# A change to a kernel

A Trainium2 kernel in raw Bass. Each change is traced through the code before it is run; then its result is given, and at the end why.

## The inputs

The reference program's inputs, by name, type and shape:

~~~text
dense_ctx: float32 [1024, 16]
ids: int32 [1024, 32]
tbl_0: float32 [12500, 32]
tbl_1: float32 [1000, 32]
tbl_2: float32 [1250, 32]
tbl_3: float32 [125000, 32]
tbl_4: float32 [1250, 32]
tbl_5: float32 [125000, 32]
tbl_6: float32 [1000, 32]
tbl_7: float32 [12500, 32]
tbl_8: float32 [125000, 32]
tbl_9: float32 [1250, 32]
tbl_10: float32 [12500, 32]
tbl_11: float32 [1250, 32]
tbl_12: float32 [1000, 32]
tbl_13: float32 [1250, 32]
tbl_14: float32 [1000, 32]
tbl_15: float32 [125000, 32]
tbl_16: float32 [1250, 32]
tbl_17: float32 [1250, 32]
tbl_18: float32 [1250, 32]
tbl_19: float32 [12500, 32]
tbl_20: float32 [1000, 32]
tbl_21: float32 [1000, 32]
tbl_22: float32 [1250, 32]
tbl_23: float32 [1000, 32]
tbl_24: float32 [1250, 32]
tbl_25: float32 [1000, 32]
tbl_26: float32 [125000, 32]
tbl_27: float32 [1250, 32]
tbl_28: float32 [125000, 32]
tbl_29: float32 [12500, 32]
tbl_30: float32 [1250, 32]
tbl_31: float32 [12500, 32]
W_top1: float32 [272, 512]
b_top1: float32 [512]
W_top2: float32 [512, 256]
b_top2: float32 [256]
W_top3: float32 [256, 1]
L0_rec_filter_0: float32 [1, 1024, 128]
L0_rec_filter_1: float32 [1, 4096, 128]
~~~

## The kernel

This version passes the check below. Lines that stand in the diff are not repeated here, as marked.

~~~python
import concourse.bass as bass
from concourse import mybir
from contextlib import ExitStack
F32 = mybir.dt.float32
F32R = mybir.dt.float32r
U32 = mybir.dt.uint32
ALU = mybir.AluOpType
ACT = mybir.ActivationFunctionType
AX = mybir.AxisListType
P = 128
BATCH, FIELDS, DIM = 1024, 32, 32
TILES = BATCH // P
N1, N2 = 128, 128
DENSE = 16
HID1, HID2 = 512, 256
STEPS = 4
GROUPS = TILES * DIM // STEPS
GROUPS_PER_TILE = DIM // STEPS
# ... lines 19 to 35 stand in the diff
def flat(g):
    return g[0] * 2 + g[1]
def is_first(g):
    return isinstance(g[0], int) and flat(g) == 0
def tile_of(group, most=TILES - 1):
    tile = group >> 3
# ... lines 42 to 47 stand in the diff
        def sb(name, shape, dt=F32):
            return ctx.enter_context(nc.sbuf_tensor(name, shape, dt))
        def pb(name):
            return ctx.enter_context(nc.psum_tensor(name, [P, 512], F32))
        def sem(name):
            return ctx.enter_context(nc.semaphore(name))
        ids_sb = sb("ids_sb", [P, TILES, FIELDS], mybir.dt.int32)
        index = sb("index", [P, 2, FIELDS], mybir.dt.int32)
        emb = sb("emb", [P, 2, FIELDS, DIM])
        emb_d = emb[:, :, :, :].rearrange("p t f d -> p t d f")
# ... lines 58 to 80 stand in the diff
        wt3 = sb("wt3", [P, HID2 // P])
        bt1 = sb("bt1", [P, HID1 // P])
# ... lines 83 to 92 stand in the diff
        gv_ps = [pb(f"gv_ps{i}") for i in range(RING_V)]
        tail_ps = [zt_ps, c_ps, *gs_ps, *gv_ps]
        ids_in = sem("ids_in")
        w0_in = sem("w0_in")
        w1_in = sem("w1_in")
        mlp_in = sem("mlp_in")
        out_done = sem("out_done")
        ident_ready = sem("ident_ready")
        index_ready = sem("index_ready")
        gathered = sem("gathered")
        w0_zeroed = sem("w0_zeroed")
        w0_summed = sem("w0_summed")
        w0_hi_ready = sem("w0_hi_ready")
        w0_ready = sem("w0_ready")
        w1_hi_ready = sem("w1_hi_ready")
        w1_ready = sem("w1_ready")
        xe_ready = sem("xe_ready")
        xs_ready = sem("xs_ready")
        z_ready = sem("z_ready")
        zt_ready = sem("zt_ready")
        z_hi_ready = sem("z_hi_ready")
        z_lo_ready = sem("z_lo_ready")
        chunk_done = sem("chunk_done")
        p_hi_ready = sem("p_hi_ready")
        p_lo_ready = sem("p_lo_ready")
        sum1_done = sem("sum1_done")
        gs_ready = sem("gs_ready")
# ... lines 120 to 130 stand in the diff
        h1_ready = sem("h1_ready")
        m2_done = sem("m2_done")
        h2_ready = sem("h2_ready")
        m3_done = sem("m3_done")
        y_ready = sem("y_ready")
        PAIRS_LOOPED = GROUPS // 2 - 1
        block = ctx.enter_context(nc.Block())
# ... lines 138 to 152 stand in the diff
            sp.dma_start(wt1[:, 0:2, :], w_top1[0:2 * P, :].rearrange("(a p) n -> p a n", p=P)).then_inc(mlp_in, 16)
            sp.dma_start(wt1[0:DENSE, 2, :], w_top1[2 * P:2 * P + DENSE, :]).then_inc(mlp_in, 16)
            sp.dma_start(wt2[:, :, :], w_top2.rearrange("(a p) n -> p a n", p=P)).then_inc(mlp_in, 16)
            sp.dma_start(wt3[:, :], w_top3).then_inc(mlp_in, 16)
            sp.dma_start(bt1[:, :], b_top1).then_inc(mlp_in, 16)
            sp.dma_start(bt2[:, :], b_top2).then_inc(mlp_in, 16)
            sp.wait_ge(y_ready, 2)
            sp.dma_start(out.rearrange("b n -> n b"), y_sb[:, :]).then_inc(out_done, 16)
            sp.wait_ge(out_done, 16)
        MLP_IN = 7 * 16
        @block.gpsimd
        def _(pool):
            def take_index(tile, buf, after):
                if after is not None:
                    pool.wait_ge(gathered, after)
                pool.tensor_copy(index[:, buf, :], ids_sb[:, bass.ds(tile, 1), :].rearrange("p a f -> p (a f)"))\
                    .then_inc(index_ready, 1)
            def gather(field, buf):
                pool.indirect_dma_start(
# ... lines 172 to 193 stand in the diff
                    for gt in range(GROUPS_PER_TILE):
                        if more and gt == 0:
                            tile = pair * 2 + odd
# ... lines 197 to 209 stand in the diff
            for field in range(FIELDS):
                gather(field, 0)
            pool.memset(ident[:, :], 0.0).then_inc(ident_ready, 1)
# ... lines 213 to 229 stand in the diff
                act.wait_ge(gathered, tile_of(flat(g)) * (FIELDS * 16) + FIELDS * 16)
            def copy_xe(g):
                tile, d = tile_of(flat(g)), (flat(g) & (GROUPS_PER_TILE - 1)) * STEPS
                src = emb_d[:, bass.ds(tile & 1, 1), bass.ds(d, STEPS), :].rearrange("p a d f -> p (a d) f")
                act.activation(xe[:, :, 0:FIELDS], src, ACT.Copy).then_inc(xe_ready, 1)
                act.activation(xe[:, :, FIELDS:XE], src[:, :, 0:XE - FIELDS], ACT.Copy).then_inc(xe_ready, 1)
            def copy_xs(g, buf):
                tile, d = tile_of(flat(g)), (flat(g) & (GROUPS_PER_TILE - 1)) * STEPS
# ... lines 238 to 259 stand in the diff
                nxt, par = later(g, 1), g[1]
                act.wait_ge(xs_ready, count(1, g, 0))
                for s in range(SLOTS):
                    if prepare and s == XE_SLOT:
                        act.wait_ge(z_ready, count(1, nxt, 0))
# ... lines 265 to 278 stand in the diff
                        copy_xs(nxt, 1 - par)
            act.wait_ge(w0_summed, 1)
            act.activation(w0_hi[:, :, :], w0_sum[:, :, :], ACT.Copy).then_inc(w0_hi_ready, 1)
            act.wait_ge(w1_in, 16)
            act.activation(w1_hi[:, :], w1_sb, ACT.Copy).then_inc(w1_hi_ready, 1)
            zero = (0, 0)
            wait_xe(zero)
            copy_xe(zero)
            copy_xs(zero, 0)
            act.wait_ge(z_ready, 1)
            copy_xe((0, 1))
            for k in range(CHUNKS):
                high(zero, k, k % 2)
            relu_high(zero, 0)
            act.wait_ge(w1_ready, 1)
            with act.Fori(0, PAIRS_LOOPED) as pair:
                for par in range(2):
                    period((pair, par), True, True)
            period((PAIRS_LOOPED, 0), True, False)
            period((PAIRS_LOOPED, 1), False, False)
            act.wait_ge(t_ready, 4)
            for a in range(2):
                act.activation(h0[:, 1, a * 512:(a + 1) * 512], tail_ps[a][:, :], ACT.Copy).then_inc(h0_ready, 1)
                act.activation(h0[0:DENSE, 2, a * 512:(a + 1) * 512], tail_ps[2 + a][0:DENSE, :], ACT.Copy)\
                    .then_inc(h0_ready, 1)
            for o in range(HID1 // P):
                for a in range(2):
                    act.wait_ge(m1_done, o * 2 + a + 1)
                    act.activation(h1[:, o, a * 512:(a + 1) * 512], tail_ps[4 + (o * 2 + a) % 4][:, :], ACT.Relu,
                                   bias=bt1[:, o:o + 1]).then_inc(h1_ready, 1)
            for o in range(HID2 // P):
                for a in range(2):
                    act.wait_ge(m2_done, o * 2 + a + 1)
                    act.activation(h2[:, o, a * 512:(a + 1) * 512], tail_ps[o * 2 + a][:, :], ACT.Relu,
                                   bias=bt2[:, o:o + 1]).then_inc(h2_ready, 1)
            for a in range(2):
                act.wait_ge(m3_done, a + 1)
# ... lines 316 to 332 stand in the diff
                                         in1=p_hi[:, buf, :].bitcast(F32), op0=ALU.max, op1=ALU.subtract)\
                    .then_inc(p_lo_ready, 1)
                if not (is_first(g)):
                    dve.wait_ge(sum1_done, count(1, g, -1))
# ... lines 337 to 375 stand in the diff
                            if s == LO_SLOT[k]:
# ... lines 377 to 430 stand in the diff
        @block.tensor
        def _(pe):
            def transpose_chunk(g, k):
                if k == 0:
# ... lines 435 to 459 stand in the diff
                pe.matmul(to, hi, w_lo, start=False, stop=False)
                pe.matmul(to, lo, w_hi, start=False, stop=True).then_inc(ready, 1)
            def period(g, layer1):
                nxt, par = later(g, 1), g[1]
                pe.wait_ge(p_lo_ready, count(1, g, 0))
                for s in range(SLOTS):
                    if layer1:
                        for k in range(CHUNKS):
                            if s == M_SLOT[k]:
                                multiply_chunk(nxt, k, ((1 - par) * CHUNKS + k) % 2)
                            if s == T_SLOT[k]:
                                transpose_chunk(nxt, k)
                    g_bank(g, s)
            pe.wait_ge(ident_ready, 2)
            for k in range(CHUNKS):
                transpose_chunk((0, 0), k)
                if k == 0:
                    pe.wait_ge(w0_ready, 1)
                multiply_chunk((0, 0), k, k % 2)
            pe.wait_ge(w1_ready, 1)
            with pe.Fori(0, PAIRS_LOOPED) as pair:
                for par in range(2):
# ... lines 482 to 493 stand in the diff
                                        ident[:, :])
                last.then_inc(t_ready, 1)
            pe.wait_ge(h0_ready, 5)
            for o in range(HID1 // P):
                for a in range(2):
                    i = o * 2 + a
                    if i >= 4:
                        pe.wait_ge(h1_ready, i - 3)
                    cols = slice(a * 512, (a + 1) * 512)
                    to = tail_ps[4 + i % 4][:, :]
                    pe.matmul(to, wt1[:, 0, o * P:(o + 1) * P], h0[:, 0, cols], start=True, stop=False)
                    pe.matmul(to, wt1[:, 1, o * P:(o + 1) * P], h0[:, 1, cols], start=False, stop=False)
                    pe.matmul(to, wt1[0:DENSE, 2, o * P:(o + 1) * P], h0[0:DENSE, 2, cols], start=False, stop=True)\
                        .then_inc(m1_done, 1)
            pe.wait_ge(h1_ready, 8)
            for o in range(HID2 // P):
                for a in range(2):
                    for k in range(HID1 // P):
                        last = pe.matmul(tail_ps[o * 2 + a][:, :], wt2[:, k, o * P:(o + 1) * P],
                                         h1[:, k, a * 512:(a + 1) * 512], start=(k == 0), stop=(k == HID1 // P - 1))
                    last.then_inc(m2_done, 1)
            pe.wait_ge(h2_ready, 4)
            for a in range(2):
                for k in range(HID2 // P):
                    last = pe.matmul(tail_ps[4 + a][0:1, :], wt3[:, k:k + 1], h2[:, k, a * 512:(a + 1) * 512],
                                     start=(k == 0), stop=(k == HID2 // P - 1))
                last.then_inc(m3_done, 1)
def kernel(**inputs):
    import numpy as np
    import concourse.bacc as bacc
    from concourse.bass_utils import run_bass_kernel_spmd
    nc = bacc.Bacc("TRN2", target_bir_lowering=False, num_devices=1)
    arrays = {}
    def dram(name, a):
        a = np.ascontiguousarray(a)
        arrays[name] = a
        return nc.dram_tensor(name, a.shape, mybir.dt.from_np(a.dtype), kind="ExternalInput").ap()
    w0 = np.asarray(inputs["L0_rec_filter_0"])[0]
    pairs = [(h, (h + k) % FIELDS) for k in range(OFFSETS) for h in range(FIELDS)][:PAIRS]
    ids = dram("ids", inputs["ids"])
    dense = dram("dense_ctx", inputs["dense_ctx"])
    tables = [dram(f"tbl_{f}", inputs[f"tbl_{f}"]) for f in range(FIELDS)]
    w_top1, w_top2 = dram("W_top1", inputs["W_top1"]), dram("W_top2", inputs["W_top2"])
    b_top1, b_top2, w_top3 = (
        dram(n, np.asarray(inputs[n]).reshape(-1, P).T) for n in ("b_top1", "b_top2", "W_top3"))
    w0_a = dram("w0_a", w0[np.array([h * FIELDS + m for h, m in pairs])])
    w0_b = dram("w0_b", w0[np.array([m * FIELDS + h for h, m in pairs])])
    w1 = dram("w1", np.asarray(inputs["L0_rec_filter_1"])[0])
    out = nc.dram_tensor("y", (BATCH, 1), F32, kind="ExternalOutput").ap()
    dlrm_tower(nc, ids, dense, tables, w_top1, b_top1, w_top2, b_top2, w_top3, w0_a, w0_b, w1, out)
    r = run_bass_kernel_spmd(nc, [arrays], core_ids=[0])
    return r.results[0]["y"]
~~~

## The check

Each version is built for the chip and then run in the instruction-level simulator with its race detector on. The run must end, and the outputs must be finite and agree with the reference within bounds. A version can fail by a data race, a semaphore race, a deadlock, NaN or inf, wrong values, a read of memory that it has not written, or a refusal by the build. The simulator fills memory that was never written with NaN and refuses most reads of bytes that still belong to an earlier tile. The race detector takes semaphore waits and drains, with what follows from them, as order. Queue order serves between TensorE's matmuls and transposes, except in the row-tile case below; on another engine it does not order a compute instruction's write after an earlier compute instruction's read, whatever the distance. It also counts as data races, when nothing orders them, two engines on one PSUM bank and 32-partition quadrant, reads included; two matmuls from different row tiles of one tiling mode into one bank and quadrant; and two Pool instructions in which different Q7 cores both read or both write the same 16 partitions, the cores being counted from each operand's start partition. A wait on an engine's compute instruction covers its earlier compute instructions. Most reads of SBUF or PSUM bytes last written under another tensor's name are refused, padding included.

## Change 1, to the kernel above

~~~diff
--- before.py
+++ after.py
@@ -19,17 +19,22 @@
 COLS = STEPS * P
 OFFSETS = FIELDS // 2 + 1
 PAIRS = FIELDS * (FIELDS // 2) + FIELDS // 2
-CHUNKS = -(-PAIRS // P)
-ZCOLS = CHUNKS * P
+FULL = FIELDS * (FIELDS // 2) // P
+CHUNKS = FULL + 1
+ORDER = [0, 1, 2, 4, 3]
+ZCOLS = FULL * P
 XE = FIELDS + FIELDS // 2
 BANKS = FIELDS * N2 // 512
 HPB = 512 // N2
 SLOTS = STEPS * BANKS
-HALF = SLOTS // 2
-HSTEP = BANKS // 2
+PATTERN = ["SVSSVSVS", "VSVSVSVS"] * (STEPS // 2)
+OWNER = "".join(PATTERN)
+S_BANKS, V_BANKS = OWNER.count("S"), OWNER.count("V")
+S_MOST = max(p.count("S") for p in PATTERN)
 RING_S, RING_V = 2, 4
 V_AHEAD = RING_V * HPB
-GATHERS_BY = [6, 6, 6, 6, 6, 2, 0, 0]
+TREE = [p.count("S") - 2 for p in PATTERN]
+GATHERS_BY = [5, 5, 5, 6, 6, 5, 0, 0]
 def count(per_group, g, event):
     pair, odd = g
     return pair * (2 * per_group) + (odd * per_group + event + 1)
@@ -42,6 +47,8 @@
     return tile if isinstance(tile, int) else tile.with_bounds(min_val=0, max_val=most)
 def later(g, n):
     return (g[0], g[1] + n)
+def own(s):
+    return OWNER[:s].count(OWNER[s]), OWNER[s - s % BANKS:s].count(OWNER[s])
 def dlrm_tower(nc, ids, dense, tables, w_top1, b_top1, w_top2, b_top2, w_top3, w0_a, w0_b, w1, out):
     ctx = ExitStack()
     with ctx:
@@ -58,23 +65,24 @@
         xe = sb("xe", [P, STEPS, XE])
         xs = sb("xs", [P, 2, STEPS, FIELDS])
         z = sb("z", [P, STEPS, ZCOLS])
+        z_far = sb("z_far", [P, STEPS * FIELDS])
         z_hi = sb("z_hi", [P, 2, COLS], F32R)
         z_lo = sb("z_lo", [P, 2, COLS], F32R)
-        w0_sb = sb("w0_sb", [P, 2, CHUNKS, N1])
-        w0_sum = sb("w0_sum", [P, CHUNKS, N1])
-        w0_hi = sb("w0_hi", [P, CHUNKS, N1], F32R)
-        w0_lo = sb("w0_lo", [P, CHUNKS, N1], F32R)
+        w0_sb = sb("w0_sb", [P, 2, FULL + STEPS, N1])
+        w0_sum = sb("w0_sum", [P, FULL + STEPS, N1])
+        w0_hi = sb("w0_hi", [P, FULL + STEPS, N1], F32R)
+        w0_lo = sb("w0_lo", [P, FULL + STEPS, N1], F32R)
         w1_hi = sb("w1_hi", [P, FIELDS * N2], F32R)
         w1_lo = sb("w1_lo", [P, FIELDS * N2], F32R)
         p_hi = sb("p_hi", [P, 2, COLS], F32R)
         p_lo = sb("p_lo", [P, 2, COLS], F32R)
-        scaled = sb("scaled", [P, 2, HSTEP * 512])
-        part_s = sb("part_s", [P, 2, N2])
-        part_v = sb("part_v", [P, 2, N2])
-        both_v = sb("both_v", [P, N2])
-        cur2 = sb("cur2", [P, N2])
+        scaled = sb("scaled", [P, 2, S_MOST * 512])
+        part_s = sb("part_s", [P, 2, STEPS, 2, N2])
+        part_v = sb("part_v", [P, 2, STEPS, 2, N2])
+        parts = sb("parts", [P, STEPS, 2, N2])
+        cur2 = sb("cur2", [P, STEPS, N2])
         sum1 = sb("sum1", [P, TILES, COLS])
-        sum2 = sb("sum2", [P, TILES + 1, N2])
+        sum2 = sb("sum2", [P, TILES + 1, STEPS * N2])
         ident = sb("ident", [P, P])
         wt1 = sb("wt1", [P, 3, HID1])
         wt2 = sb("wt2", [P, HID1 // P, HID2])
@@ -83,10 +91,12 @@
         bt2 = sb("bt2", [P, HID2 // P])
         dense_sb = sb("dense_sb", [P, TILES, DENSE])
         h0 = sb("h0", [P, 3, BATCH])
-        h1 = sb("h1", [P, HID1 // P, BATCH])
-        h2 = sb("h2", [P, HID2 // P, BATCH])
         y_sb = sb("y_sb", [1, BATCH])
-        w1_sb = scaled[:, :, :].rearrange("p a n -> p (a n)")
+        z2 = sb("z2", [P, TILES, N2])
+        flat_scaled = scaled[:, :, :].rearrange("p a n -> p (a n)")
+        w1_sb = flat_scaled[:, 0:FIELDS * N2]
+        h1 = flat_scaled[:, 0:HID1 // P * BATCH].rearrange("p (o b) -> p o b", b=BATCH)
+        h2 = z[:, :, :].rearrange("p c k -> p (c k)").rearrange("p (o b) -> p o b", b=BATCH)
         zt_ps = pb("zt_ps")
         c_ps = pb("c_ps")
         gs_ps = [pb(f"gs_ps{i}") for i in range(RING_S)]
@@ -120,11 +130,12 @@
         gv_ready = sem("gv_ready")
         gs_free = sem("gs_free")
         added = sem("added")
-        both_ready = sem("both_ready")
-        part_s_ready = sem("part_s_ready")
         tree = sem("tree")
+        folded = sem("folded")
+        parts_ready = sem("parts_ready")
         cur2_ready = sem("cur2_ready")
         sum2_done = sem("sum2_done")
+        z2_ready = sem("z2_ready")
         t_ready = sem("t_ready")
         h0_ready = sem("h0_ready")
         m1_done = sem("m1_done")
@@ -138,15 +149,16 @@
         @block.sync
         def _(sp):
             sp.dma_start(ids_sb[:, :, :], ids.rearrange("(t p) f -> p t f", p=P)).then_inc(ids_in, 16)
-            full = (CHUNKS - 1) * P
             sp.wait_ge(w0_zeroed, 1)
-            sp.dma_start(w0_sb[:, 0, 0:CHUNKS - 1, :],
-                         w0_a[0:full, :].rearrange("(c p) n -> p c n", p=P)).then_inc(w0_in, 16)
-            sp.dma_start(w0_sb[0:PAIRS - full, 0, CHUNKS - 1, :], w0_a[full:PAIRS, :]).then_inc(w0_in, 16)
+            sp.dma_start(w0_sb[:, 0, 0:FULL, :],
+                         w0_a[0:ZCOLS, :].rearrange("(c p) n -> p c n", p=P)).then_inc(w0_in, 16)
             sp.dma_start(w0_sb[FIELDS:P, 1, 0, :], w0_b[FIELDS:P, :]).then_inc(w0_in, 16)
-            sp.dma_start(w0_sb[:, 1, 1:CHUNKS - 1, :],
-                         w0_b[P:full, :].rearrange("(c p) n -> p c n", p=P)).then_inc(w0_in, 16)
-            sp.dma_start(w0_sb[0:PAIRS - full, 1, CHUNKS - 1, :], w0_b[full:PAIRS, :]).then_inc(w0_in, 16)
+            sp.dma_start(w0_sb[:, 1, 1:FULL, :],
+                         w0_b[P:ZCOLS, :].rearrange("(c p) n -> p c n", p=P)).then_inc(w0_in, 16)
+            for c in range(STEPS):
+                rows = slice(c * FIELDS, c * FIELDS + PAIRS - ZCOLS)
+                sp.dma_start(w0_sb[rows, 0, FULL + c, :], w0_a[ZCOLS:PAIRS, :]).then_inc(w0_in, 16)
+                sp.dma_start(w0_sb[rows, 1, FULL + c, :], w0_b[ZCOLS:PAIRS, :]).then_inc(w0_in, 16)
             sp.dma_start(w1_sb.rearrange("p (h n) -> p h n", n=N2),
                          w1.rearrange("(h m) n -> m h n", m=N1)).then_inc(w1_in, 16)
             sp.dma_start(dense_sb[:, :, :], dense.rearrange("(t p) k -> p t k", p=P)).then_inc(mlp_in, 16)
@@ -172,22 +184,25 @@
                     out=emb[:, buf, field, :], out_offset=None, in_=tables[field],
                     in_offset=bass.IndirectOffsetOnAxis(ap=index[:, buf, field:field + 1].bitcast(U32), axis=0),
                 ).then_inc(gathered, 16)
-            def add_up(pair, step):
-                n = pair * (2 * GROUPS_PER_TILE * STEPS) + step
-                buf = step % 2
-                pool.wait_ge(gs_free, n * HSTEP + HSTEP + RING_S)
-                pool.tensor_tensor(scaled[:, buf, 0:1024], scaled[:, buf, 0:1024], scaled[:, buf, 1024:2048],
-                                   ALU.add).then_inc(tree, 1)
-                pool.wait_ge(tree, n * 3 + 1)
-                pool.tensor_tensor(scaled[:, buf, 0:512], scaled[:, buf, 0:512], scaled[:, buf, 512:1024],
-                                   ALU.add).then_inc(tree, 1)
-                pool.wait_ge(tree, n * 3 + 2)
-                pool.tensor_tensor(scaled[:, buf, 0:256], scaled[:, buf, 0:256], scaled[:, buf, 256:512],
-                                   ALU.add).then_inc(tree, 1)
-                pool.wait_ge(tree, n * 3 + 3)
-                pool.wait_ge(cur2_ready, n + 1)
-                pool.tensor_tensor(part_s[:, buf, :], scaled[:, buf, 0:128], scaled[:, buf, 128:256],
-                                   ALU.add).then_inc(part_s_ready, 1)
+            def add_up(pair, group, c):
+                g = pair * (2 * GROUPS_PER_TILE) + group
+                buf, banks = scaled[:, c % 2, :], PATTERN[c].count("S")
+                here = g * S_BANKS + RING_S + sum(p.count("S") for p in PATTERN[:c])
+                done = g * sum(TREE) + sum(TREE[:c])
+                pool.wait_ge(gs_free, here + 4)
+                pool.tensor_tensor(buf[:, 0:1024], buf[:, 0:1024], buf[:, 1024:2048], ALU.add).then_inc(tree, 1)
+                pool.wait_ge(tree, done + 1)
+                pool.tensor_tensor(buf[:, 0:512], buf[:, 0:512], buf[:, 512:1024], ALU.add).then_inc(tree, 1)
+                for b in range(4, banks):
+                    pool.wait_ge(gs_free, here + b + 1)
+                    pool.wait_ge(tree, done + b - 2)
+                    pool.tensor_tensor(buf[:, 0:512], buf[:, 0:512], buf[:, b * 512:(b + 1) * 512],
+                                       ALU.add).then_inc(tree, 1)
+                if c == 0:
+                    pool.wait_ge(parts_ready, g + 1)
+                pool.wait_ge(tree, done + banks - 2)
+                to = part_s[:, group % 2, c, :, :].rearrange("p a n -> p (a n)")
+                pool.tensor_tensor(to, buf[:, 0:256], buf[:, 256:512], ALU.add).then_inc(folded, 1)
             def two_tiles(pair, last):
                 for odd in range(2):
                     more = not (last and odd)
@@ -197,13 +212,13 @@
                             pool.wait_ge(xs_ready, tile * GROUPS_PER_TILE + 1)
                             take_index(tile + 1, 1 - odd, tile * (FIELDS * 16) + FIELDS * 16)
                             pool.wait_ge(index_ready, tile + 2)
-                        add_up(pair, (odd * GROUPS_PER_TILE + gt) * STEPS)
+                        add_up(pair, odd * GROUPS_PER_TILE + gt, 0)
                         if more:
                             at = sum(GATHERS_BY[:gt])
                             for field in range(at, at + GATHERS_BY[gt]):
                                 gather(field, 1 - odd)
                         for c in range(1, STEPS):
-                            add_up(pair, (odd * GROUPS_PER_TILE + gt) * STEPS + c)
+                            add_up(pair, odd * GROUPS_PER_TILE + gt, c)
             pool.wait_ge(ids_in, 16)
             take_index(0, 0, None)
             pool.wait_ge(index_ready, 1)
@@ -213,17 +228,18 @@
             pool.wait_ge(ident_ready, 1)
             pool.affine_select(out=ident[:, :], in_=ident[:, :], compare_op=ALU.not_equal, fill=1.0,
                                base=0, pattern=[[-1, P]], channel_multiplier=1).then_inc(ident_ready, 1)
-            pool.memset(part_s[:, :, :], 0.0).then_inc(part_s_ready, 2)
+            pool.memset(part_s[:, :, :, :, :], 0.0).then_inc(folded, 2)
             with pool.Fori(0, TILES // 2 - 1) as pair:
                 two_tiles(pair, False)
             two_tiles(TILES // 2 - 1, True)
-        T_SLOT = [1 + 5 * k for k in range(CHUNKS)]
+        T_SLOT = [0, 5, 10, 15, 19]
         HI_SLOT = T_SLOT
-        LO_SLOT = [2 + 5 * k for k in range(CHUNKS)]
-        M_SLOT = [5 + 5 * k for k in range(CHUNKS)]
-        P_HI_SLOT, P_LO_SLOT = 26, 27
-        XE_SLOT, XS_SLOT = 8, 16
-        Z_SLOT = [23, 25, 29, 31]
+        LO_SLOT = [t + 1 for t in T_SLOT]
+        M_SLOT = [5, 10, 15, 19, 23]
+        P_HI_SLOT, P_LO_SLOT = 24, 25
+        XE_SLOT, XS_SLOT = 18, 9
+        Z_SLOT = [28, 31]
+        JOIN_SLOT = [12, 13, 14]
         @block.scalar
         def _(act):
             def wait_xe(g):
@@ -238,22 +254,25 @@
                 src = emb_d[:, bass.ds(tile & 1, 1), bass.ds(d, STEPS), :].rearrange("p a d f -> p (a d) f")
                 act.activation(xs[:, buf, :, :], src, ACT.Copy).then_inc(xs_ready, 1)
             def high(g, k, buf):
+                cols = P if ORDER[k] == FULL else COLS
                 act.wait_ge(zt_ready, count(CHUNKS, g, k))
                 if not (is_first(g) and k < 2):
                     act.wait_ge(chunk_done, count(CHUNKS, g, k - 2))
-                act.activation(z_hi[:, buf, :], zt_ps[:, :], ACT.Copy).then_inc(z_hi_ready, 1)
+                act.activation(z_hi[:, buf, 0:cols], zt_ps[:, 0:cols], ACT.Copy).then_inc(z_hi_ready, 1)
             def relu_high(g, buf):
                 act.wait_ge(chunk_done, count(CHUNKS, g, CHUNKS - 1))
                 act.activation(p_hi[:, buf, :], c_ps[:, :], ACT.Relu).then_inc(p_hi_ready, 1)
-            def scale_bank(g, c, q):
-                i = c * HSTEP + q
-                act.wait_ge(gs_ready, count(HALF, g, i))
-                if q == 0:
-                    act.wait_ge(part_s_ready, count(STEPS, g, c))
+            def scale_bank(g, s):
+                c, q = s // BANKS, s % BANKS
+                i, at = own(s)
+                if at == 0:
+                    act.wait_ge(folded, count(STEPS, g, c))
+                act.wait_ge(gs_ready, count(S_BANKS, g, i))
+                bank = gs_ps[(g[1] % 2 * S_BANKS + i) % RING_S]
                 for j in range(HPB):
-                    h = 2 * q * HPB + j
-                    last = act.activation(scaled[:, c % 2, (q * HPB + j) * N2:(q * HPB + j + 1) * N2],
-                                          gs_ps[i % RING_S][:, j * N2:(j + 1) * N2], ACT.Copy,
+                    h = q * HPB + j
+                    last = act.activation(scaled[:, c % 2, (at * HPB + j) * N2:(at * HPB + j + 1) * N2],
+                                          bank[:, j * N2:(j + 1) * N2], ACT.Copy,
                                           scale=xs[:, g[1] % 2, c, h:h + 1])
                 last.then_inc(gs_free, 1)
             def period(g, layer1, prepare):
@@ -265,14 +284,14 @@
                         wait_xe(later(g, 2))
                     if layer1:
                         if s == XS_SLOT:
-                            act.wait_ge(added, V_AHEAD + count(HALF * HPB, g, -1))
+                            act.wait_ge(added, V_AHEAD + count(V_BANKS * HPB, g, -1))
                         for k in range(CHUNKS):
                             if s == HI_SLOT[k]:
                                 high(nxt, k, ((1 - par) * CHUNKS + k) % 2)
                         if s == P_HI_SLOT:
                             relu_high(nxt, 1 - par)
-                    if s % 2 == 0:
-                        scale_bank(g, s // BANKS, s % BANKS // 2)
+                    if OWNER[s] == "S":
+                        scale_bank(g, s)
                     if prepare and s == XE_SLOT:
                         copy_xe(later(g, 2))
                     if layer1 and s == XS_SLOT:
@@ -316,17 +335,21 @@
                 act.activation(y_sb[:, a * 512:(a + 1) * 512], tail_ps[4 + a][0:1, :], ACT.Copy).then_inc(y_ready, 1)
         @block.vector
         def _(dve):
-            def products(c):
-                row = xe[:, c, 0:FIELDS]
+            def products(half):
+                row = xe[:, 2 * half, 0:FIELDS]
                 part = row.ap[0]
-                here = bass.AP(row.tensor, row.offset, [part, [0, OFFSETS], [1, FIELDS]])
-                beyond = bass.AP(row.tensor, row.offset, [part, [1, OFFSETS], [1, FIELDS]])
-                to = z[:, c, 0:OFFSETS * FIELDS].rearrange("p (k h) -> p k h", h=FIELDS)
+                here = bass.AP(row.tensor, row.offset, [part, [XE, 2], [0, OFFSETS - 1], [1, FIELDS]])
+                beyond = bass.AP(row.tensor, row.offset, [part, [XE, 2], [1, OFFSETS - 1], [1, FIELDS]])
+                to = z[:, 2 * half:2 * half + 2, :].rearrange("p c (k h) -> p c k h", h=FIELDS)
                 return dve.tensor_tensor(to, here, beyond, ALU.mult)
+            def far_products():
+                return dve.tensor_tensor(z_far[:, :].rearrange("p (c h) -> p c h", h=FIELDS),
+                                         xe[:, :, 0:FIELDS], xe[:, :, FIELDS // 2:XE], ALU.mult)
             def low(g, k, buf):
+                cols = P if ORDER[k] == FULL else COLS
                 dve.wait_ge(z_hi_ready, count(CHUNKS, g, k))
-                dve.tensor_tensor(z_lo[:, buf, :], zt_ps[:, :], z_hi[:, buf, :].bitcast(F32), ALU.subtract)\
-                    .then_inc(z_lo_ready, 1)
+                dve.tensor_tensor(z_lo[:, buf, 0:cols], zt_ps[:, 0:cols], z_hi[:, buf, 0:cols].bitcast(F32),
+                                  ALU.subtract).then_inc(z_lo_ready, 1)
             def relu_low(g, buf):
                 dve.wait_ge(p_hi_ready, count(1, g, 0))
                 dve.scalar_tensor_tensor(out=p_lo[:, buf, :], in0=c_ps[:, :], scalar=0.0,
@@ -337,39 +360,48 @@
                 total = sum1[:, bass.ds(tile_of(flat(g)), 1), :].rearrange("p a n -> p (a n)")
                 dve.scalar_tensor_tensor(out=total, in0=c_ps[:, :], scalar=0.0, in1=total,
                                          op0=ALU.max, op1=ALU.add).then_inc(sum1_done, 1)
-            def scale_and_add(g, c, q):
-                i = c * HSTEP + q
-                dve.wait_ge(gv_ready, count(HALF, g, i))
+            def scale_and_add(g, s):
+                c, q = s // BANKS, s % BANKS
+                i, at = own(s)
+                dve.wait_ge(gv_ready, count(V_BANKS, g, i))
+                bank = gv_ps[(g[1] % 2 * V_BANKS + i) % RING_V]
                 for j in range(HPB):
-                    n, h = q * HPB + j, (2 * q + 1) * HPB + j
-                    src, run = gv_ps[i % RING_V][:, j * N2:(j + 1) * N2], part_v[:, n % 2, :]
+                    h = q * HPB + j
+                    src, run = bank[:, j * N2:(j + 1) * N2], part_v[:, g[1] % 2, c, j % 2, :]
                     by = xs[:, g[1] % 2, c, h:h + 1]
-                    if n < 2:
-                        if n == 0:
-                            dve.wait_ge(both_ready, count(STEPS, g, c))
+                    if at == 0 and j < 2:
                         op = dve.tensor_scalar(run, src, by, None, ALU.mult)
                     else:
-                        dve.wait_ge(added, V_AHEAD + count(HALF * HPB, g, c * HSTEP * HPB + n - 2))
+                        dve.wait_ge(added, V_AHEAD + count(V_BANKS * HPB, g, i * HPB + j - 2))
                         op = dve.scalar_tensor_tensor(out=run, in0=src, scalar=by, in1=run,
                                                       op0=ALU.mult, op1=ALU.add)
                     op.then_inc(added, 1)
-            def join(g, c):
-                dve.wait_ge(added, V_AHEAD + count(HALF * HPB, g, (c + 1) * HSTEP * HPB - 1))
-                dve.wait_ge(cur2_ready, count(STEPS, g, c) + 1)
-                dve.tensor_tensor(both_v[:, :], part_v[:, 0, :], part_v[:, 1, :], ALU.add).then_inc(both_ready, 1)
-            def finish(g, c):
-                dve.wait_ge(both_ready, count(STEPS, g, c))
-                dve.wait_ge(part_s_ready, count(STEPS, g, c) + 1)
-                dve.wait_ge(sum2_done, count(STEPS, g, c))
-                dve.tensor_tensor(cur2[:, :], both_v[:, :], part_s[:, (c + 1) % 2, :], ALU.add).then_inc(cur2_ready, 1)
-                dve.wait_ge(cur2_ready, count(STEPS, g, c) + 1)
-                tile = tile_of(flat(g) + (GROUPS_PER_TILE if c else GROUPS_PER_TILE - 1), TILES)
-                total = sum2[:, bass.ds(tile, 1), :].rearrange("p a n -> p (a n)")
-                dve.scalar_tensor_tensor(out=total, in0=cur2[:, :], scalar=0.0, in1=total,
-                                         op0=ALU.max, op1=ALU.add).then_inc(sum2_done, 1)
+            def join(g, stage):
+                buf = (g[1] + 1) % 2
+                if stage == 0:
+                    dve.wait_ge(folded, count(STEPS, g, 0) + 1)
+                    dve.wait_ge(added, V_AHEAD + count(V_BANKS * HPB, g, -1))
+                    dve.tensor_tensor(parts[:, :, :, :], part_v[:, buf, :, :, :], part_s[:, buf, :, :, :],
+                                      ALU.add).then_inc(parts_ready, 1)
+                if stage == 1:
+                    dve.wait_ge(parts_ready, count(1, g, 0) + 1)
+                    dve.tensor_tensor(cur2[:, :, :], parts[:, :, 0, :], parts[:, :, 1, :], ALU.add)\
+                        .then_inc(cur2_ready, 1)
+                if stage == 2:
+                    dve.wait_ge(cur2_ready, count(1, g, 0))
+                    dve.wait_ge(sum2_done, count(1, g, 0))
+                    tile = tile_of(flat(g) + GROUPS_PER_TILE - 1, TILES)
+                    total = sum2[:, bass.ds(tile, 1), :].rearrange("p a n -> p (a n)")
+                    dve.scalar_tensor_tensor(out=total, in0=cur2[:, :, :].rearrange("p c n -> p (c n)"), scalar=0.0,
+                                             in1=total, op0=ALU.max, op1=ALU.add).then_inc(sum2_done, 1)
+            def prepare_products(g):
+                dve.wait_ge(xe_ready, count(2, g, 1))
+                if not is_first(g):
+                    dve.wait_ge(zt_ready, count(CHUNKS, g, -1))
             def period(g, layer1, prepare):
                 nxt, par = later(g, 1), g[1]
                 dve.wait_ge(xs_ready, count(1, g, 0))
+                dve.wait_ge(parts_ready, count(1, g, 0))
                 for s in range(SLOTS):
                     if layer1:
                         for k in range(CHUNKS):
@@ -377,54 +409,48 @@
                                 low(nxt, k, ((1 - par) * CHUNKS + k) % 2)
                         if s == P_LO_SLOT:
                             relu_low(nxt, 1 - par)
-                    if prepare:
-                        for c in range(STEPS):
-                            if s == Z_SLOT[c]:
-                                if c == 0:
-                                    dve.wait_ge(xe_ready, count(2, later(g, 2), 1))
-                                    dve.wait_ge(zt_ready, count(CHUNKS, nxt, CHUNKS - 1))
-                                last = products(c)
-                                if c == STEPS - 1:
-                                    last.then_inc(z_ready, 1)
-                    c, q = s // BANKS, s % BANKS // 2
-                    if s % BANKS == BANKS - 1:
-                        finish(g, c)
-                    if s % 2:
-                        scale_and_add(g, c, q)
-                    if s % BANKS == BANKS - 1:
-                        join(g, c)
+                    if prepare and s == Z_SLOT[0]:
+                        prepare_products(later(g, 2))
+                        products(0)
+                        far_products()
+                    if prepare and s == Z_SLOT[1]:
+                        products(1).then_inc(z_ready, 1)
+                    for stage in range(3):
+                        if s == JOIN_SLOT[stage]:
+                            join(g, stage)
+                    if OWNER[s] == "V":
+                        scale_and_add(g, s)
             dve.memset(w0_sb[:, :, :, :], 0.0).then_inc(w0_zeroed, 1)
-            dve.memset(z[:, :, OFFSETS * FIELDS:ZCOLS], 0.0).then_inc(gs_free, RING_S)
-            dve.memset(part_v[:, :, :], 0.0).then_inc(added, V_AHEAD)
-            dve.memset(sum1[:, :, :], 0.0)
-            dve.memset(cur2[:, :], 0.0).then_inc(cur2_ready, 1)
+            dve.memset(part_v[:, :, :, :, :], 0.0).then_inc(added, V_AHEAD)
+            dve.memset(parts[:, :, :, :], 0.0).then_inc(parts_ready, 1)
+            dve.memset(sum1[:, :, :], 0.0).then_inc(gs_free, RING_S)
             dve.memset(sum2[:, :, :], 0.0).then_inc(sum2_done, 1)
-            dve.memset(both_v[:, :], 0.0).then_inc(both_ready, 1)
-            dve.wait_ge(w0_in, 5 * 16)
+            dve.wait_ge(w0_in, (3 + 2 * STEPS) * 16)
             dve.tensor_tensor(w0_sum[:, :, :], w0_sb[:, 0, :, :], w0_sb[:, 1, :, :], ALU.add).then_inc(w0_summed, 1)
             dve.wait_ge(w0_hi_ready, 1)
             dve.tensor_tensor(w0_lo[:, :, :], w0_sum[:, :, :], w0_hi[:, :, :].bitcast(F32), ALU.subtract)\
                 .then_inc(w0_ready, 1)
             dve.wait_ge(w1_hi_ready, 1)
             dve.tensor_tensor(w1_lo[:, :], w1_sb, w1_hi[:, :].bitcast(F32), ALU.subtract).then_inc(w1_ready, 1)
-            dve.wait_ge(xe_ready, 2)
-            for c in range(STEPS):
-                last = products(c)
-            last.then_inc(z_ready, 1)
-            for k in range(CHUNKS):
-                low((0, 0), k, k % 2)
-            relu_low((0, 0), 0)
-            dve.wait_ge(xe_ready, 4)
-            dve.wait_ge(zt_ready, CHUNKS)
-            for c in range(STEPS):
-                last = products(c)
-            last.then_inc(z_ready, 1)
+            for g in ((0, 0), (0, 1)):
+                prepare_products(g)
+                products(0)
+                far_products()
+                products(1).then_inc(z_ready, 1)
+                if is_first(g):
+                    for k in range(CHUNKS):
+                        low(g, k, k % 2)
+                    relu_low(g, 0)
             with dve.Fori(0, PAIRS_LOOPED) as pair:
                 for par in range(2):
                     period((pair, par), True, True)
             period((PAIRS_LOOPED, 0), True, False)
             period((PAIRS_LOOPED, 1), False, False)
-            finish((PAIRS_LOOPED, 1), STEPS)
+            for stage in range(3):
+                join((PAIRS_LOOPED, 2), stage)
+            dve.wait_ge(sum2_done, GROUPS + 2)
+            dve.tensor_reduce(z2[:, :, :], sum2[:, 1:TILES + 1, :].rearrange("p t (c n) -> p t n c", n=N2),
+                              AX.X, ALU.add).then_inc(z2_ready, 1)
             dve.wait_ge(sum1_done, GROUPS)
             dve.tensor_reduce(h0[:, 0, :].rearrange("p (t b) -> p t b", b=P),
                               sum1[:, :, :].rearrange("p t (c b) -> p t b c", b=P), AX.X, ALU.add).then_inc(h0_ready, 1)
@@ -435,25 +461,34 @@
                     pe.wait_ge(z_ready, count(1, g, 0))
                 if not (is_first(g) and k == 0):
                     pe.wait_ge(z_lo_ready, count(CHUNKS, g, k - 1))
-                for c in range(STEPS):
-                    last = pe.transpose(zt_ps[:, c * P:(c + 1) * P], z[:, c, k * P:(k + 1) * P], ident[:, :])
+                if ORDER[k] == FULL:
+                    last = pe.transpose(zt_ps[:, 0:P], z_far[:, :], ident[:, :])
+                else:
+                    for c in range(STEPS):
+                        last = pe.transpose(zt_ps[:, c * P:(c + 1) * P], z[:, c, ORDER[k] * P:(ORDER[k] + 1) * P],
+                                            ident[:, :])
                 last.then_inc(zt_ready, 1)
             def multiply_chunk(g, k, buf):
-                if k == 0 and not (is_first(g)):
+                if k == 0 and not is_first(g):
                     pe.wait_ge(sum1_done, count(1, g, -1))
                 pe.wait_ge(z_lo_ready, count(CHUNKS, g, k))
-                pe.matmul(c_ps[:, :], w0_hi[:, k, :], z_hi[:, buf, :], start=(k == 0), stop=False)
-                pe.matmul(c_ps[:, :], w0_hi[:, k, :], z_lo[:, buf, :], start=False, stop=False)
-                pe.matmul(c_ps[:, :], w0_lo[:, k, :], z_hi[:, buf, :], start=False, stop=(k == CHUNKS - 1))\
-                    .then_inc(chunk_done, 1)
+                for n, (w, x) in enumerate(((w0_hi, z_hi), (w0_hi, z_lo), (w0_lo, z_hi))):
+                    if ORDER[k] == FULL:
+                        for c in range(STEPS):
+                            last = pe.matmul(c_ps[:, c * P:(c + 1) * P], w[:, FULL + c, :], x[:, buf, 0:P],
+                                             start=False, stop=False)
+                    else:
+                        last = pe.matmul(c_ps[:, :], w[:, ORDER[k], :], x[:, buf, :],
+                                         start=(k == 0 and n == 0), stop=(k == CHUNKS - 1 and n == 2))
+                last.then_inc(chunk_done, 1)
             def g_bank(g, s):
-                c, q, i = s // BANKS, s % BANKS, s // 2
-                ready, ring = (gv_ready, gv_ps) if s % 2 else (gs_ready, gs_ps)
-                if s % 2:
-                    pe.wait_ge(added, count(HALF * HPB, g, (i + 1) * HPB - 1))
+                c, q, (i, _) = s // BANKS, s % BANKS, own(s)
+                if OWNER[s] == "V":
+                    pe.wait_ge(added, count(V_BANKS * HPB, g, (i + 1) * HPB - 1))
+                    to, ready = gv_ps[(g[1] % 2 * V_BANKS + i) % RING_V][:, :], gv_ready
                 else:
-                    pe.wait_ge(gs_free, count(HALF, g, i))
-                to = ring[i % len(ring)][:, :]
+                    pe.wait_ge(gs_free, count(S_BANKS, g, i))
+                    to, ready = gs_ps[(g[1] % 2 * S_BANKS + i) % RING_S][:, :], gs_ready
                 hi, lo = (p[:, g[1] % 2, c * P:(c + 1) * P] for p in (p_hi, p_lo))
                 w_hi, w_lo = (w[:, q * 512:(q + 1) * 512] for w in (w1_hi, w1_lo))
                 pe.matmul(to, hi, w_hi, start=True, stop=False)
@@ -482,12 +517,12 @@
                     period((pair, par), True)
             period((PAIRS_LOOPED, 0), True)
             period((PAIRS_LOOPED, 1), False)
-            pe.wait_ge(sum2_done, GROUPS * STEPS + 2)
-            pe.wait_ge(gs_free, GROUPS * HALF + RING_S)
+            pe.wait_ge(z2_ready, 1)
+            pe.wait_ge(gs_free, GROUPS * S_BANKS + RING_S)
             pe.wait_ge(mlp_in, MLP_IN)
             for a in range(2):
                 for t in range(4):
-                    last = pe.transpose(tail_ps[a][:, t * P:(t + 1) * P], sum2[:, 1 + a * 4 + t, :], ident[:, :])
+                    last = pe.transpose(tail_ps[a][:, t * P:(t + 1) * P], z2[:, a * 4 + t, :], ident[:, :])
                 last.then_inc(t_ready, 1)
                 for t in range(4):
                     last = pe.transpose(tail_ps[2 + a][0:DENSE, t * P:(t + 1) * P], dense_sb[:, a * 4 + t, :],
~~~

### Trace

1. Hunks in order.
- Constants: `FULL`=4, `CHUNKS`=5, `ZCOLS`=512, `S_BANKS`=5+4+5+4=18, `V_BANKS`=14, `S_MOST`=5, `TREE`=[3,2,3,2], `V_AHEAD`=16.
- `own(s)`: index among the owner's banks in the group and in the step.
- Buffers: new `z_far`, `parts`, `z2`; larger `w0_*`, `scaled`, `part_s`, `part_v`, `cur2`, `sum2`.
- `h1` and `w1_sb` become views of `scaled`, `h2` a view of `z`.
- Semaphores: `folded`, `parts_ready`, `z2_ready` replace `both_ready`, `part_s_ready`.
- SP: 11 `w0_in` DMAs.
- Pool: new `add_up`, memset of `part_s`; new slot tables.
- ACT: `high`, `scale_bank`, `period`.
- DVE: `products`, `far_products`, `scale_and_add`, three-stage `join`, memsets, `z2` reduce.
- PE: far chunk, `g_bank`, tail.

2. Space, bytes per partition. `ids_sb` 1024, `index` 256, `emb` 8192, `xe` 768, `xs` 1024, `z` 8192, `z_far` 512, `z_hi`/`z_lo` 8192, `w0_sb` 8192, `w0_sum/hi/lo` 12288, `w1_hi/lo` 32768, `p_hi/lo` 8192: 89600. `scaled` 20480, `part_s`+`part_v` 16384, `parts` 4096, `cur2` 2048, `sum1` 16384, `sum2` 18432, `ident` 512: 78336. `wt1` 6144, `wt2` 4096, small 544, `h0` 12288, `y_sb` 4096, `z2` 4096: 31264. Total 199200, about 194.5 KiB. The Trainium skill, SBUF — State Buffer, gives about 208 KiB usable: it fits.

3. Weights. `w0_in` gets 3+8 DMAs, the wait is `(3 + 2 * STEPS) * 16`=176, the full count. All of `w0_sb` is zeroed first (`w0_zeroed`). Block `FULL + c` holds 16 rows at partitions 32c..32c+15. `z_far[:, c*32+h]` = `xe[c,h]*xe[c,h+16]`, transposed to partition 32c+h; block c picks step c, h<16, pairs 512..527. The far matmuls use all 128 partitions, so no row tiling. k=0 (`start=True`) writes all 512 columns of `c_ps`, so the far matmuls accumulate; k=4 carries `stop`.

4. Ring order. `gs_ps[(par*18+i)%2]` and `gv_ps[(par*14+i)%4]` follow the running index 18G+i and 14G+i, since 36 and 28 divide by 2 and 4. PE waits `gs_free` ≥ 18G+i+1; with the initial 2 that means bank 18G+i-2 is read. PE waits `added` ≥ 56G+4(i+1); minus 16 that is the bank four back. Both rings close.

5. Pool tree. G=0, c=0: `here`=2, wait `gs_free` ≥ 6 is four banks; b=4 waits ≥ 7 and `tree` ≥ 2; the fold waits `tree` ≥ 3. c=1: `here`=7, `done`=3, waits 4, then 5. Each group adds 10 to `tree`. `folded` starts at 2; ACT waits 4G+c+1, the fold of step n-2, which used the same half of `scaled`. At G=0 ACT's write of `scaled` follows `act.wait_ge(w1_ready, 1)`, which closes the `w1_sb` reads.

6. `part_s` and `part_v`. `parts_ready` starts at 1; the join in period G' brings it to G'+2 and reads buffer (G'+1)%2. Pool's fold of group G waits ≥ G+1, the join of period G-1, which read buffer G%2. DVE's period waits the same value before `tensor_scalar` overwrites `part_v`. Stage 0 waits `folded` ≥ 4G+2, all folds of G-1, and `added` ≥ 16+56G. At G=0 those are the two memsets.

7. Who orders the write of `parts` after its previous read? Stage 1 of period G-1 reads it and raises `cur2_ready` to G; stage 2 of G-1 waits `cur2_ready` ≥ `count(1, g, 0)` = G on DVE. That precedes stage 0 of period G. At G=0 the period's `parts_ready` ≥ 1 covers the memset.

8. Who orders the write of `cur2` after its previous read? The old `finish` had `dve.wait_ge(sum2_done, count(STEPS, g, c))` before writing `cur2`. Now stage 1 waits only `parts_ready`, and `sum2_done` ≥ G+1 comes in stage 2, after the write. Queue order does not serve. A wait on a later DVE instruction would: stage 0 of period G waits `added` ≥ 16+56G, the last `scale_and_add` operation of G-1 at slot 30 (`PATTERN[3][6]` is V). The read of `cur2` in G-1 is at slot 14, earlier on DVE, so it is covered. The final `join((PAIRS_LOOPED, 2), ...)` waits `added` ≥ 16+56·64 likewise. The write is ordered.

9. `sum2`. Period 0 adds zeros into tile (0+7)>>3=0; period G puts group G-1 into tile 1+((G-1)>>3); final G=64 gives tile 8. `sum2_done` ends at 1+65=66=`GROUPS + 2`. ReLU applies per step before the `z2` reduce over c. PE waits `z2_ready`.

10. `sum1` memset, now carrying `gs_free`. The first `relu_low` has no `sum1_done` wait, but `dve.wait_ge(w0_hi_ready, 1)` follows from `w0_summed`, a DVE instruction after all memsets.

11. `products`. One `z_ready` increment, on `products(1)`, covers `products(0)` and `far_products`. `zt_ready` ≥ 5g means all transposes of g-1 are done. ACT's rewrite of `xe` waits `z_ready`. `beyond` reaches column 15+31=46 <48; four-dimensional patterns with three free dims, both inputs starting at partition 0.

12. Do the slots close a cycle? PE slot 5: multiply 0 (`z_lo` from DVE slot 1), transpose 1; ACT slot 5 `high` waits it; PE slot 19: multiply 3 (low at 16), transpose 4; ACT slot 19 waits `chunk_done` of k=2 (PE slot 15); PE 23 needs DVE low at 20. ACT slot 18 waits `z_ready` from the previous period. DVE slot 12 needs Pool's c=3 fold of G-1, which needs ACT slot 31 of G-1 and the join of G-2. ACT slot 9 waits `added` for the end of G-1. DVE slot 28 waits `xe_ready` from ACT slot 18. ACT's `wait_xe` for the first group of tile t+1 falls in period 8t+6; `GATHERS_BY` sums to 32 and ends at gt=5. Every wait points to an earlier slot.

13. `xs` and `emb`. `copy_xs` at slot 9 overwrites `xs[1-par]`: DVE's reads are covered by the `added` wait; ACT's own reads of G-1 end at slot 31, and the wait on `folded` at slot 9 (`PATTERN[1][1]`, at=0, c=1) is only ≥ 4G+2, i.e. fold c=3 of G-1, which waited `gs_free` for that slot-31 activation. `scale_bank` is written before `copy_xs`, so it is ordered. Gathers into `emb[1-odd]` follow `xs_ready` ≥ 8·tile+1, later on ACT than the last copies from that half.

14. `gathered`: waits are whole-tile counts; `take_index` waits the previous tile's full count before new gathers are issued.

15. Tail aliases. `h1` shares the tensor `scaled`, so no foreign name. ACT writes it after `m1_done`, after PE's `z2_ready` wait, after the final join's `folded` ≥ 4·64+2=258, all Pool folds. `h2` (shape [128,2,1024]) is written after `m2_done`, later on PE than all transposes of `z`. `tail_ps[0..3]`: `zt_ps` and `c_ps` DVE readers precede `z2`; ACT readers are covered by `gs_free` ≥ 64·18+2. `gv_ps` readers precede `z2`.

16. PSUM banks. `zt_ps`: ACT read, then DVE after `z_hi_ready`, PE after `z_lo_ready`. The far chunk reads only columns 0:128, freshly written. The body of `copy_xs` callers and `index_ready` start-up lines are printed and unchanged; nothing deciding is omitted.

17. No count mismatch, cycle or unordered access was found. The riskiest accesses are the `cur2` write, closed by `dve.wait_ge(added, V_AHEAD + count(V_BANKS * HPB, g, -1))`, and the `xs` rewrite, closed by `act.wait_ge(folded, count(STEPS, g, c))`. The forecast is a pass.

Verdict before the run: it passes the check (chance of passing: 77 in 100).

### Result

The version passed the check.

## Why change 1 passed

A near version failed with a data race:

~~~text
PsumBankConflict: PSUM bank conflict (core 0): PE WRITE(c_ps) and the earlier PE WRITE(c_ps) both use PSUM bank 1, partitions 0-31, and nothing orders them: the earlier instruction is PE instruction #23 and engine PE is only synchronized with PE instructions through #22. PSUM collision: two Tensor Engine matmuls from different row tiles (stationary operands at SBUF partitions 0 and 32, tiling mode 32x128) write the same PSUM bank quadrant (partitions 0-127 and 0-127) without ordering. The PE array runs different row tiles of one tiling mode concurrently; on trn2 this is NRT error 1004 (PSUM_COLLISION) at 4 or more fp32 columns per matmul and silently wrong sums at 1-2 columns.
[cut]
~~~

From that version to this one:

~~~diff
--- before.py
+++ after.py
@@ -69,8 +69,8 @@
         z_hi = sb("z_hi", [P, 2, COLS], F32R)
         z_lo = sb("z_lo", [P, 2, COLS], F32R)
-        w0_sb = sb("w0_sb", [P, 2, CHUNKS, N1])
-        w0_sum = sb("w0_sum", [P, CHUNKS, N1])
-        w0_hi = sb("w0_hi", [P, CHUNKS, N1], F32R)
-        w0_lo = sb("w0_lo", [P, CHUNKS, N1], F32R)
+        w0_sb = sb("w0_sb", [P, 2, FULL + STEPS, N1])
+        w0_sum = sb("w0_sum", [P, FULL + STEPS, N1])
+        w0_hi = sb("w0_hi", [P, FULL + STEPS, N1], F32R)
+        w0_lo = sb("w0_lo", [P, FULL + STEPS, N1], F32R)
         w1_hi = sb("w1_hi", [P, FIELDS * N2], F32R)
         w1_lo = sb("w1_lo", [P, FIELDS * N2], F32R)
@@ -158,6 +158,6 @@
             for c in range(STEPS):
                 rows = slice(c * FIELDS, c * FIELDS + PAIRS - ZCOLS)
-                sp.dma_start(w0_sb[rows, 0, FULL, :], w0_a[ZCOLS:PAIRS, :]).then_inc(w0_in, 16)
-                sp.dma_start(w0_sb[rows, 1, FULL, :], w0_b[ZCOLS:PAIRS, :]).then_inc(w0_in, 16)
+                sp.dma_start(w0_sb[rows, 0, FULL + c, :], w0_a[ZCOLS:PAIRS, :]).then_inc(w0_in, 16)
+                sp.dma_start(w0_sb[rows, 1, FULL + c, :], w0_b[ZCOLS:PAIRS, :]).then_inc(w0_in, 16)
             sp.dma_start(w1_sb.rearrange("p (h n) -> p h n", n=N2),
                          w1.rearrange("(h m) n -> m h n", m=N1)).then_inc(w1_in, 16)
@@ -476,6 +476,5 @@
                     if ORDER[k] == FULL:
                         for c in range(STEPS):
-                            rows = slice(c * FIELDS, (c + 1) * FIELDS)
-                            last = pe.matmul(c_ps[:, c * P:(c + 1) * P], w[rows, FULL, :], x[rows, buf, 0:P],
+                            last = pe.matmul(c_ps[:, c * P:(c + 1) * P], w[:, FULL + c, :], x[:, buf, 0:P],
                                              start=False, stop=False)
                     else:
~~~

The riskiest place is the far chunk (`ORDER[k] == FULL`), where four matmuls per pass write four 128-column ranges of the one bank `c_ps`.

The near version took `w[rows, FULL, :]` and `x[rows, buf, 0:P]` with `rows = slice(c * FIELDS, (c + 1) * FIELDS)`, so step 0 had its stationary operand at partition 0 and step 1 at partition 32. Those are the two row tiles that the message names, in tiling mode 32x128, with nothing that orders the later one after PE instruction #23. Disjoint columns do not help.

The rule comes from the message, and the Trainium skill, PSUM — Partial Sum Buffer, agrees: TensorE writes from different row tiles of one tiling mode into one bank and quadrant collide, with error 1004 at four or more fp32 columns. Each of these matmuls writes 128.

The passing line is `pe.matmul(c_ps[:, c * P:(c + 1) * P], w[:, FULL + c, :], x[:, buf, 0:P], ...)`. It uses all 128 partitions, so there is no row tiling and queue order serves. The values stay right because `w0_sb` has `FULL + STEPS` = 8 blocks, is zeroed before `w0_zeroed`, and block `FULL + c` is loaded only at partitions 32c..32c+15. The zero rows cancel the other steps. The chip was not run.

The trace in hindsight. Step 3 decided it: "The far matmuls use all 128 partitions, so no row tiling." Step 17 did not rank that access among the riskiest.

Step 16 is false at "unchanged": ACT's `period`, which calls `copy_xs`, is printed but changed, in its `added` count, in its `scale_bank` call and through `XS_SLOT`, 16 to 9. Its "nothing deciding is omitted" holds, since every marked gap stands in the diff.

Step 1 is false where `w1_sb` is said to become a view of `scaled`: the removed line `w1_sb = scaled[:, :, :].rearrange("p a n -> p (a n)")` shows that it already was one. Step 12's "Every wait points to an earlier slot" is too strong: ACT's `high` in slot 5 waits for PE's transpose of slot 5, and `scale_bank` waits for the bank that PE fills in the same slot. PE waits for neither of these within that slot, so no cycle follows.

Step 2's 199200 bytes, step 6's 4G+2, step 9's 66 and step 15's 258 recount correctly. The pass settles the `cur2` and `xs` doubts of steps 8 and 13 for the race detector.

To carry over. When a change adds several matmuls into column ranges of one PSUM bank, check the start partition and row count of their operands: slices at partitions 0, 32, 64, 96 are different row tiles, which queue order does not order when they are of one tiling mode and write one bank and quadrant. Full 128-partition operands with zero-padded weights avoid this, provided the zeroing is ordered before the loads.
